# A change to a kernel

A Trainium2 kernel in raw Bass. Each change is traced through the code before it is run; then its result is given, and at the end why.

## The inputs

From the reference program:

~~~python
kernel_name = 'mk_macaron_d1_jaxref_r8_69a1c3'
~~~

The reference program's inputs, by name, type and shape:

~~~text
L0_attn_x: float32 [4, 1024, 128]
L0_attn_Wq: float32 [128, 128]
L0_attn_bq: float32 [128]
L0_attn_Wk: float32 [128, 128]
L0_attn_bk: float32 [128]
L0_attn_Wv: float32 [128, 128]
L0_attn_bv: float32 [128]
L0_attn_Wq2: float32 [128, 128]
L0_attn_bq2: float32 [128]
L0_attn_Wk2: float32 [128, 128]
L0_attn_bk2: float32 [128]
L0_attn_Wv2: float32 [128, 128]
L0_attn_bv2: float32 [128]
L0_attn_Wo: float32 [128, 128]
L0_attn_bo: float32 [128]
L0_attn_gamma: float32 [128]
L0_attn_beta: float32 [128]
L0_ffn_gate_w: float32 [8, 128]
L0_ffn_w1: float32 [8, 128, 512]
L0_ffn_b1: float32 [8, 512]
L0_ffn_w2: float32 [8, 512, 128]
L0_ffn_b2: float32 [8, 128]
~~~

## The kernel

This version passes the check below.

~~~python
from contextlib import ExitStack
import concourse.bass as bass
from concourse import mybir
P = 128
B, L, D = 4, 1024, 128
E, F, TOPK = 8, 512, 2
H, DH = 16, 8
J = L // P
NC = TOPK * J
FC = F // P
NT = (L * TOPK - E) // P + E
SLOTS = NT * P
NTP = NT + 2
XS = 16.0
EPS_FFN, EPS_ATTN_OUT, EPS_QK = 1e-5, 1e-3, 1e-6
ALU = mybir.AluOpType
ACT = mybir.ActivationFunctionType
AX = mybir.AxisListType.X
F32, F16, I32 = mybir.dt.float32, mybir.dt.float16, mybir.dt.int32
U32, U8 = mybir.dt.uint32, mybir.dt.uint8
HALF = 2
RMAX = bass.bass_isa.ReduceOp.max
def macaron(nc, A_x, Wq, bq, Wk, bk, Wv, bv, Wq2, bq2, Wk2, bk2, Wv2, bv2, Wo, bo, gamma, beta,
            gate_w, w1, b1, w2, b2, out):
    with ExitStack() as ctx:
        def sb(name, shape, dt=F32):
            return ctx.enter_context(nc.sbuf_tensor(name, shape, dt))
        def ps(name, shape, dt=F32):
            return ctx.enter_context(nc.psum_tensor(name, shape, dt))
        def sem(name):
            return ctx.enter_context(nc.semaphore(name))
        s_x_in = sem("x_in")
        s_w1_in = sem("w1_in")
        s_w2_in = sem("w2_in")
        s_b1_in = sem("b1_in")
        s_b2_in = sem("b2_in")
        s_gate_in = sem("gate_in")
        s_wqkv_in = sem("wqkv_in")
        s_wqkv2_in = sem("wqkv2_in")
        s_wo_in = sem("wo_in")
        s_bcol_in = sem("bcol_in")
        s_brow_in = sem("brow_in")
        s_zero_set = sem("zero_set")
        s_xs_zeroed = sem("xs_zeroed")
        s_consts = sem("consts")
        s_dve_order = sem("dve_order")
        s_absmax = sem("absmax")
        s_absmax_all = sem("absmax_all")
        s_scales = sem("scales")
        s_w1_hi = sem("w1_hi")
        s_w2_hi = sem("w2_hi")
        s_w1_lo = sem("w1_lo")
        s_w2_lo = sem("w2_lo")
        s_b1_hi = sem("b1_hi")
        s_b1_lo = sem("b1_lo")
        s_sel16 = sem("sel16")
        s_b2_zero = sem("b2_zero")
        s_gate_ps = sem("gate_ps")
        s_gate_sb = sem("gate_sb")
        s_wT_ps = sem("wT_ps")
        s_wT_sb = sem("wT_sb")
        s_wf_ps = sem("wf_ps")
        s_wf_sb = sem("wf_sb")
        s_bf_ps = sem("bf_ps")
        s_bf_sb = sem("bf_sb")
        s_ln_stats = sem("ln_stats")
        s_xn = sem("xn")
        s_xhi = sem("xhi")
        s_xs_rows = sem("xs_rows")
        s_xnT_ps = sem("xnT_ps")
        s_xnT_sb = sem("xnT_sb")
        s_logits = sem("logits")
        s_zs = sem("zs")
        s_ez = sem("ez")
        s_e2 = sem("e2")
        s_z2 = sem("z2")
        s_tile_counts = sem("tile_counts")
        s_prefix = sem("prefix")
        s_eids = sem("eids")
        s_gates = sem("gates")
        s_gT_ps = sem("gT_ps")
        s_gT_sb = sem("gT_sb")
        s_b2_ps = sem("b2_ps")
        s_b2_added = sem("b2_added")
        s_pos = sem("pos")
        s_xT_ps = sem("xT_ps")
        s_xT_sb = sem("xT_sb")
        s_h_ps = sem("h_ps")
        s_h_hi = sem("h_hi")
        s_h_lo = sem("h_lo")
        s_y_ps = sem("y_ps")
        s_y_sb = sem("y_sb")
        s_y_stored = sem("y_stored")
        s_gathered = sem("gathered")
        s_comb = sem("comb")
        s_xa = sem("xa")
        s_xaT_ps = sem("xaT_ps")
        s_xaT_sb = sem("xaT_sb")
        s_v_ps = sem("v_ps")
        s_v_sb = sem("v_sb")
        s_q_ps = sem("q_ps")
        s_k_ps = sem("k_ps")
        s_zq = sem("zq")
        s_zk = sem("zk")
        s_eq = sem("eq")
        s_ek = sem("ek")
        s_fq = sem("fq")
        s_fk = sem("fk")
        s_s_ps = sem("s_ps")
        s_s_sb = sem("s_sb")
        s_o_ps = sem("o_ps")
        s_o_sb = sem("o_sb")
        s_oT_ps = sem("oT_ps")
        s_oT_sb = sem("oT_sb")
        s_wo_ps = sem("wo_ps")
        s_yn = sem("yn")
        s_x2 = sem("x2")
        s_out_stored = sem("out_stored")
        scattered = [sem(f"scattered{b}") for b in range(B)]
        slots_in = [[sem(f"slots_in{i}{k}") for k in "abc"] for i in range(2)]
        xs_dram = [nc.dram_tensor(f"xs_dram{b}", [SLOTS, 2 * D], F16).ap() for b in range(B)]
        y_dram = [nc.dram_tensor(f"y_dram{b}", [SLOTS, D], F32).ap() for b in range(B)]
        x = sb("x", [P, B * J, D])
        w1_bytes = sb("w1_bytes", [P, E * 2 * F * HALF], U8)
        w2_bytes = sb("w2_bytes", [P, E * 2 * F * HALF], U8)
        w1s, w2s = w1_bytes[:].bitcast(F16), w2_bytes[:].bitcast(F16)
        wraw = sb("wraw", [P, E * F])
        wraw2 = sb("wraw2", [P, E * F])
        b1raw = sb("b1raw", [40, F])
        b1s = sb("b1s", [P, F], F16)
        b1h = sb("b1h", [40, F], F16)
        sel_bytes = sb("sel_bytes", [P, E * P * HALF], U8)
        sel = sel_bytes[:].bitcast(F16)
        b2bd = sb("b2bd", [P, J * D])
        gate_sb = sb("gate_sb", [E, D])
        gateT = sb("gateT", [P, E])
        wq_sb = sb("wq_sb", [P, 3, D])
        wqT = sb("wqT", [P, 3, D])
        wq2_sb = sb("wq2_sb", [P, 3, D])
        wf = sb("wf", [P, 3, D])
        wo_sb = sb("wo_sb", [P, D])
        bcol = sb("bcol", [P, 4])
        brow = sb("brow", [P, 5, D])
        bfold = sb("bfold", [P, 2, D])
        bvcol = sb("bvcol", [P, 1])
        amax = sb("amax", [P, 4])
        amax_all = sb("amax_all", [P, 4])
        scl = sb("scl", [P, 8])
        ident = sb("ident", [P, P])
        ident16 = sb("ident16", [P, P], F16)
        tri = sb("tri", [P, P])
        ones = sb("ones", [P, P])
        headmask = sb("headmask", [P, P])
        rev = sb("rev", [P, E])
        thr = sb("thr", [P, J])
        tnum = sb("tnum", [P, NTP])
        keep = sb("keep", [P, B * E * NC])
        z0 = sb("z0", [P, 64])
        st = sb("st", [P, B * J, 6])
        lnw = sb("lnw", [P, 8, B * J])
        lni = sb("lni", [P, B * J], I32)
        xn = sb("xn", [P, 2, J, D])
        xnT = sb("xnT", [P, L])
        xs = sb("xs", [P, B * J, 2 * D], F16)
        zl = sb("zl", [P, 4, B * J, E])
        small = sb("small", [P, 8, B * J])
        masks = sb("masks", [P, B, E, NC])
        incl = sb("incl", [P, B, E, NC])
        mpos = sb("mpos", [P, B, E, NC])
        cnt = sb("cnt", [P, 6, B, E])
        cmp = sb("cmp", [P, B, E, J])
        cmpt = sb("cmpt", [1, B, NTP, E])
        eidf = sb("eidf", [1, B, NTP])
        eidw = sb("eidw", [1, B, NT])
        eids = sb("eids", [1, 2 * B * NT], I32)
        posf = sb("posf", [P, 3, B, NC], I32)
        posr = sb("posr", [P, B, NC])
        rows = sb("rows", [P, 2 * B, NC], I32)
        g12 = sb("g12", [P, 2 * B, NC])
        gT = sb("gT", [P, 2, P])
        xsort = [sb(f"xsort{i}", [P, NT, 2 * D], F16) for i in range(2)]
        xT = sb("xT", [P, 2, 2 * P], F16)
        hh = sb("hh", [P, 2, F], F16)
        hl = sb("hl", [P, 2, F], F16)
        yall = sb("yall", [P, NT, D])
        yg = wraw2[:, 0:NC * D].rearrange("p (c d) -> p c d", c=NC)
        qk = wraw2[:, NC * D:].rearrange("p (i j d) -> p i j d", i=2, j=J)
        xaT, vT = wraw[:, 0:L], wraw[:, L:2 * L]
        tmp = wraw[:, 2 * L:].rearrange("p (i j d) -> p i j d", i=2, j=J)
        sbd = sb("sbd", [P, P])
        qks = sb("qks", [P, J, H])
        rq = sb("rq", [P, J, H])
        LB = [ps(f"LB{i}", [P, 512]) for i in range(4)]
        xTp = ps("xTp", [P, 1024], F16)
        hp = [ps(f"hp{i}", [P, 512]) for i in range(2)]
        yp = ps("yp", [P, 512])
        def xb(b):
            return x[:, b * J:(b + 1) * J, :]
        def lb3(i):
            return LB[i][:, :].rearrange("p (j d) -> p j d", j=4)
        PLAN = [("R", 0, [0, 1, 2, 3]), ("C", 0), ("C", 1), ("C", 2), ("M", 0), ("M", 1), ("R", 1, [0, 1]),
                ("C", 3), ("C", 4), ("M", 2), ("M", 3), ("R", 1, [2, 3]), ("C", 5), ("F", 0), ("C", 6),
                ("F", 1), ("C", 7), ("F", 2), ("F", 3)]
        SPLIT = [(0, 5), (5, 13), (13, NT)]
        def r_index(f, bs):
            return 0 if f == 0 else 1 + bs[0] // 2
        def stats_count(kind, f, bs):
            n = 0
            for job in PLAN:
                if job[0] == "R":
                    n += 1
                    if kind == "R" and (f, bs) == job[1:]:
                        return n
                if job[0] == "M":
                    if kind == "M" and f == job[1]:
                        return n + 1 + bs
                    n += 2
        def steps(engine, first, two_steps, step):
            first()
            step(0, 0)
            with engine.Fori(1, NT - 3, 2) as t:
                two_steps(t)
            two_steps(NT - 2)
        def beyond(t):
            return isinstance(t, int) and t >= NT
        block = ctx.enter_context(nc.Block())
        @block.sync
        def _(sp):
            for b in range(B):
                sp.dma_start(xb(b), A_x[b].rearrange("(p j) h -> p j h", j=J)).then_inc(s_x_in, 16)
            sp.dma_start(gate_sb[:], gate_w).then_inc(s_gate_in, 16)
            sp.dma_start(wraw[:].rearrange("p (e f) -> p e f", e=E), w1.rearrange("e p f -> p e f")).then_inc(s_w1_in, 16)
            for r in (0, 32):
                sp.dma_start(b1raw[r:r + E, :], b1).then_inc(s_b1_in, 16)
            sp.dma_start(wraw2[:].rearrange("p (e c d) -> p e c d", e=E, c=FC),
                         w2.rearrange("e (c p) d -> p e c d", p=P)).then_inc(s_w2_in, 16)
            def load_slots(i):
                sp.wait_ge(scattered[i % B], 16 * NC * (i // B + 1))
                if i >= 2:
                    sp.wait_ge(s_xT_ps, NT * (i - 1))
                else:
                    sp.wait_ge(s_xs_zeroed, 16 * B)
                src = xs_dram[i % B].rearrange("(p t) c -> p t c", t=NT)
                for (lo, hi), landed in zip(SPLIT, slots_in[i % 2]):
                    sp.dma_start(xsort[i % 2][:, lo:hi, :], src[:, lo:hi, :]).then_inc(landed, 16)
            def store_slots(i):
                dst = y_dram[i % B].rearrange("(p t) c -> p t c", t=NT)
                for lo, hi in SPLIT:
                    sp.wait_ge(s_y_sb, NT * i + hi)
                    sp.dma_start(dst[:, lo:hi, :], yall[:, lo:hi, :]).then_inc(s_y_stored, 16)
            load_slots(0)
            load_slots(1)
            for i in range(2 * B):
                store_slots(i)
                if i + 2 < 2 * B:
                    load_slots(i + 2)
            for b in range(B):
                sp.wait_ge(s_comb, B + b + 1)
                sp.dma_start(out[b].rearrange("(p j) h -> p j h", j=J), xb(b)).then_inc(s_out_stored, 16)
            sp.wait_ge(s_out_stored, 16 * B)
        @block.gpsimd
        def _(pool):
            g = nc.gpsimd
            n = 0
            def order(ins):
                nonlocal n
                n += 1
                ins.then_inc(s_consts, 1)
                pool.wait_ge(s_consts, n)
            order(g.memset(ones[:], 1.0))
            order(g.affine_select(ident[:], ones[:], [[-1, P]], ALU.is_equal, 0.0, base=0, channel_multiplier=1))
            order(g.affine_select(tri[:], ones[:], [[1, P]], ALU.is_gt, 0.0, base=0, channel_multiplier=-1))
            hm = headmask[:].rearrange("p (h e) -> p h e", e=DH)
            order(g.affine_select(hm, ones[:].rearrange("p (h e) -> p h e", e=DH), [[-DH, H], [0, DH]], ALU.is_ge, 0.0,
                                  base=0, channel_multiplier=1))
            order(g.affine_select(hm, hm, [[DH, H], [0, DH]], ALU.is_ge, 0.0, base=DH - 1, channel_multiplier=-1))
            order(g.iota(rev[:], [[-1, E]], base=E, channel_multiplier=0, allow_small_or_imprecise_dtypes=True))
            order(g.iota(thr[:], [[P, J]], base=0, channel_multiplier=0, allow_small_or_imprecise_dtypes=True))
            order(g.iota(tnum[:], [[1, NTP]], base=0, channel_multiplier=0, allow_small_or_imprecise_dtypes=True))
            order(g.memset(keep[:], 1.0))
            order(g.memset(keep[:].rearrange("p (g c) -> p g c", c=NC)[:, :, 0:1], 0.0))
            pool.wait_ge(s_zero_set, 1)
            for b in range(B):
                pool.dma_start(xs_dram[b].rearrange("(p t) c -> p t c", t=NT), xsort[0][:]).then_inc(s_xs_zeroed, 16)
            pool.wait_ge(s_b2_zero, 1)
            for r in range(2):
                for j in range(J):
                    k = r * 64 + j * E
                    pool.dma_start(b2bd[k:k + E, j * D:(j + 1) * D], b2).then_inc(s_b2_in, 16)
            pool.wait_ge(s_absmax, 1)
            g.partition_all_reduce(amax_all[:, 0:2], amax[:, 0:2], P, RMAX).then_inc(s_absmax_all, 1)
            pool.wait_ge(s_absmax, 2)
            g.partition_all_reduce(amax_all[:, 2:3], amax[:, 2:3], P, RMAX).then_inc(s_absmax_all, 1)
            def scatter(i):
                b = i % B
                pool.wait_ge(s_pos, i + 1)
                pool.wait_ge(s_xs_rows, i + 1)
                if i == 0:
                    pool.wait_ge(s_xs_zeroed, 16 * B)
                for c in range(NC):
                    g.indirect_dma_start(
                        out=xs_dram[b], out_offset=bass.IndirectOffsetOnAxis(ap=rows[:, i, c:c + 1], axis=0),
                        in_=xs[:, b * J + c % J, :], in_offset=None).then_inc(scattered[b], 16)
            def gather(i):
                b = i % B
                pool.wait_ge(s_y_stored, 16 * len(SPLIT) * (i + 1))
                if i:
                    pool.wait_ge(s_comb, i)
                for c in range(NC):
                    g.indirect_dma_start(
                        out=yg[:, c, :], out_offset=None, in_=y_dram[b],
                        in_offset=bass.IndirectOffsetOnAxis(ap=rows[:, i, c:c + 1], axis=0)).then_inc(s_gathered, 16)
            for i in range(B):
                scatter(i)
            gather(0)
            gather(1)
            scatter(4)
            scatter(5)
            gather(2)
            gather(3)
            scatter(6)
            scatter(7)
            for i in range(B, 2 * B):
                gather(i)
        @block.tensor
        def _(pe):
            mm, tr = nc.tensor.matmul, nc.tensor.transpose
            def setup():
                pe.wait_ge(s_consts, 10)
                pe.wait_ge(s_gate_in, 16)
                tr(LB[0][:, 0:E], gate_sb[:], ident[0:E, 0:E]).then_inc(s_gate_ps, 1)
            def fold():
                pe.wait_ge(s_wqkv_in, 16 * 3)
                for i in range(3):
                    last = tr(LB[1][:, i * D:(i + 1) * D], wq_sb[:, i, :], ident[:])
                last.then_inc(s_wT_ps, 1)
                pe.wait_ge(s_wT_sb, 1)
                pe.wait_ge(s_wqkv2_in, 16 * 3)
                for i in range(3):
                    last = mm(LB[1][:, i * D:(i + 1) * D], wqT[:, i, :], wq2_sb[:, i, :], start=True, stop=True)
                last.then_inc(s_wf_ps, 1)
            def fold_biases():
                pe.wait_ge(s_bcol_in, 16 * 4)
                for i in range(2):
                    mm(LB[3][:, i * D:(i + 1) * D], bcol[:, i:i + 1].broadcast_to([P, P]), wq2_sb[:, i, :], start=True, stop=True)
                mm(LB[3][:, 2 * D:2 * D + 1], wq2_sb[:, 2, :], bcol[:, 2:3], start=True, stop=True).then_inc(s_bf_ps, 1)
            def route(f, bs):
                for b in bs:
                    i = f * B + b
                    pe.wait_ge(s_xn, i + 1)
                    if i:
                        pe.wait_ge(s_xnT_sb, i)
                    if i == 0:
                        pe.wait_ge(s_gate_sb, 1)
                    if i == 1:
                        pe.wait_ge(s_wf_sb, 1)
                    if b == bs[0] and f:
                        pe.wait_ge(s_x2, bs[-1] + 1)
                    for j in range(J):
                        last = tr(LB[j // 4][:, (j % 4) * P:(j % 4 + 1) * P], xn[:, b % 2, j, :], ident[:])
                    last.then_inc(s_xnT_ps, 1)
                    pe.wait_ge(s_xnT_sb, i + 1)
                    for j in range(J):
                        last = mm(LB[2][:, (b * J + j) * E:(b * J + j + 1) * E], xnT[:, j * P:(j + 1) * P], gateT[:],
                                  start=True, stop=True)
                    last.then_inc(s_logits, 1)
                    if i == 0:
                        fold()
                q = r_index(f, bs)
                pe.wait_ge(s_tile_counts, q + 1)
                for k, lhs in enumerate((tri, ones)):
                    for b in bs:
                        last = mm(LB[3][:, (k * B + b) * E:(k * B + b + 1) * E], lhs[:], incl[:, b, :, NC - 1],
                                  start=True, stop=True)
                last.then_inc(s_prefix, 1)
                pe.wait_ge(s_gates, q + 1)
                pe.wait_ge(s_eids, q + 1)
                for h in range(len(bs) // 2):
                    b = bs[2 * h]
                    last = tr(LB[3][:, h * P:(h + 1) * P], zl[:, 3, b * J:(b + 2) * J, :].rearrange("p j e -> p (j e)"), ident[:])
                last.then_inc(s_gT_ps, 1)
                pe.wait_ge(s_gT_sb, q + 1)
                if f == 0:
                    pe.wait_ge(s_b2_in, 16 * 2 * J)
                for b in bs:
                    h, r = (b - bs[0]) // 2, 64 * (b % 2)
                    if b != bs[0]:
                        pe.wait_ge(s_b2_added, f * B + b)
                    for k in range(2):
                        last = mm(LB[k][:], gT[r:r + 64, h, :], b2bd[r:r + 64, k * 512:(k + 1) * 512], start=True, stop=True)
                    last.then_inc(s_b2_ps, 1)
                if f == 0:
                    fold_biases()
            def ffn(i):
                g0 = i * NT
                slots = xsort[i % 2][:].rearrange("p t c -> p (t c)")
                def experts(t):
                    word = pe.value_load(eids[0:1, bass.ds(t + g0, 1)])
                    return [pe.snap(w % E) for w in (word, word // E, word // (E * E))]
                def slot_rows(t):
                    return [slots[:, bass.ds(t * (2 * D) + k * D, D)] for k in range(2)]
                def weights(table, e):
                    pick = sel_bytes[:, bass.ds(e * (P * HALF), P * HALF)].bitcast(F16)
                    return pick, [[table[:, bass.ds(e * (2 * F * HALF) + (part * F + c * P) * HALF, P * HALF)].bitcast(F16)
                                   for part in range(2)] for c in range(FC)]
                def address(aps, stationary):
                    for ap in aps:
                        pe.lower_ap(ap, for_matmul_weights=stationary)
                def turn(t, src):
                    for k in range(2):
                        last = tr(xTp[:, k * P:(k + 1) * P], src[k], ident16[:])
                    last.then_inc(s_xT_ps, 1)
                def up(t, p, pick, w, src):
                    pe.wait_ge(s_xT_sb, t + (g0 + 1))
                    hi, lo = xT[:, p, 0:P], xT[:, p, P:2 * P]
                    for c, (wh, wl) in enumerate(w):
                        o = hp[p][:, c * P:(c + 1) * P]
                        mm(o, b1s[:, c * P:(c + 1) * P], pick, start=True, stop=False)
                        mm(o, wh, hi, start=False, stop=False)
                        mm(o, wh, lo, start=False, stop=False)
                        last = mm(o, wl, hi, start=False, stop=True)
                        if c == 0 and not beyond(t + 1):
                            turn(t + 1, src)
                    last.then_inc(s_h_ps, 1)
                def down(t, p, w):
                    pe.wait_ge(s_h_lo, t + (g0 + 1))
                    if not (isinstance(t, int) and t + g0 == 0):
                        pe.wait_ge(s_y_sb, t + g0)
                    for c, (wh, wl) in enumerate(w):
                        h1, h2 = hh[:, p, c * P:(c + 1) * P], hl[:, p, c * P:(c + 1) * P]
                        mm(yp[:, 0:D], h1, wh, start=(c == 0), stop=False)
                        mm(yp[:, 0:D], h1, wl, start=False, stop=False)
                        last = mm(yp[:, 0:D], h2, wh, start=False, stop=(c == FC - 1))
                    last.then_inc(s_y_ps, 1)
                def one_step(t, p, e_now, e_next):
                    if not beyond(t + 1):
                        pick, w1e = weights(w1_bytes, e_next)
                        address([part for chunk in w1e for part in chunk], True)
                        address([pick], False)
                    src = slot_rows(t + 2) if not beyond(t + 2) else []
                    address(src, True)
                    if not beyond(t + 1):
                        up(t + 1, 1 - p, pick, w1e, src)
                    _, w2e = weights(w2_bytes, e_now)
                    address([part for chunk in w2e for part in chunk], False)
                    down(t, p, w2e)
                def step(t, p):
                    e = experts(t)
                    one_step(t, p, e[0], e[1])
                def two_steps(t):
                    e = experts(t)
                    one_step(t, 1, e[0], e[1])
                    one_step(t + 1, 0, e[1], e[2])
                def first():
                    pe.wait_ge(s_eids, 1 if i < B else (2 if i < 6 else 3))
                    if i == 0:
                        pe.wait_ge(s_w1_hi, 1)
                        pe.wait_ge(s_w1_lo, 1)
                        pe.wait_ge(s_b1_lo, 1)
                        pe.wait_ge(s_sel16, 1)
                    for landed in slots_in[i % 2]:
                        pe.wait_ge(landed, 16 * (i // 2 + 1))
                    turn(0, slot_rows(0))
                    up(0, 0, *weights(w1_bytes, experts(0)[0]), slot_rows(1))
                    if i == 0:
                        pe.wait_ge(s_w2_hi, 1)
                        pe.wait_ge(s_w2_lo, 1)
                steps(pe, first, two_steps, step)
            def attend(b):
                pe.wait_ge(s_xa, b + 1)
                for j in range(J):
                    last = tr(LB[j // 4][:, (j % 4) * P:(j % 4 + 1) * P], tmp[:, 0, j, :], ident[:])
                last.then_inc(s_xaT_ps, 1)
                pe.wait_ge(s_xaT_sb, b + 1)
                for k in range(2):
                    last = mm(LB[k][:], wf[:, 2, :], xaT[:, k * 512:(k + 1) * 512], start=True, stop=True)
                last.then_inc(s_v_ps, 1)
                for j in range(J):
                    last = mm(LB[2 + j // 4][:, (j % 4) * D:(j % 4 + 1) * D], xaT[:, j * P:(j + 1) * P], wf[:, 1, :],
                              start=True, stop=True)
                last.then_inc(s_k_ps, 1)
                pe.wait_ge(s_v_sb, b + 1)
                for j in range(J):
                    last = mm(LB[j // 4][:, (j % 4) * D:(j % 4 + 1) * D], xaT[:, j * P:(j + 1) * P], wf[:, 0, :],
                              start=True, stop=True)
                last.then_inc(s_q_ps, 1)
                pe.wait_ge(s_zk, b + 1)
                pe.wait_ge(s_fq, b + 1)
                pe.wait_ge(s_fk, b + 1)
                for j in range(J):
                    last = mm(LB[2][:, 0:P], qk[:, 1, j, :], qk[:, 0, j, :], start=(j == 0), stop=(j == J - 1))
                last.then_inc(s_s_ps, 1)
                pe.wait_ge(s_s_sb, b + 1)
                for j in range(J):
                    last = mm(LB[j // 4][:, (j % 4) * D:(j % 4 + 1) * D], vT[:, j * P:(j + 1) * P], sbd[:], start=True, stop=True)
                last.then_inc(s_o_ps, 1)
                pe.wait_ge(s_o_sb, b + 1)
                for j in range(J):
                    last = tr(LB[j // 4][:, (j % 4) * P:(j % 4 + 1) * P], tmp[:, 1, j, :], ident[:])
                last.then_inc(s_oT_ps, 1)
                pe.wait_ge(s_oT_sb, b + 1)
                for j in range(J):
                    last = mm(LB[2 + j // 4][:, (j % 4) * D:(j % 4 + 1) * D], xaT[:, j * P:(j + 1) * P], wo_sb[:], start=True, stop=True)
                last.then_inc(s_wo_ps, 1)
            setup()
            for job in PLAN:
                if job[0] == "R":
                    route(job[1], job[2])
                elif job[0] == "C":
                    ffn(job[1])
                elif job[0] == "M":
                    if job[1] == 0:
                        pe.wait_ge(s_wf_sb, 1)
                        pe.wait_ge(s_bf_sb, 1)
                        pe.wait_ge(s_wo_in, 16)
                        pe.wait_ge(s_b2_added, B)
                    attend(job[1])
        @block.scalar
        def _(act):
            a = nc.scalar.activation
            def setup():
                for i, w in enumerate((Wq, Wk, Wv)):
                    act.dma_start(wq_sb[:, i, :], w).then_inc(s_wqkv_in, 16)
                for i, w in enumerate((Wq2, Wk2, Wv2)):
                    act.dma_start(wq2_sb[:, i, :], w).then_inc(s_wqkv2_in, 16)
                act.dma_start(wo_sb[:], Wo).then_inc(s_wo_in, 16)
                for i, v in enumerate((bq, bk, bv, bv2)):
                    act.dma_start(bcol[:, i:i + 1], v.rearrange("(p a) -> p a", a=1)).then_inc(s_bcol_in, 16)
                for i, v in enumerate((bq2, bk2, bo, gamma, beta)):
                    act.dma_start(brow[:, i, :], v.rearrange("(a d) -> a d", a=1).broadcast_to([P, D])).then_inc(s_brow_in, 16)
                act.wait_ge(s_gate_ps, 1)
                a(gateT[:], LB[0][:, 0:E], ACT.Copy).then_inc(s_gate_sb, 1)
            def fold():
                act.wait_ge(s_wT_ps, 1)
                a(wqT[:].rearrange("p i d -> p (i d)"), LB[1][:, 0:3 * D], ACT.Copy).then_inc(s_wT_sb, 1)
                act.wait_ge(s_wf_ps, 1)
                a(wf[:].rearrange("p i d -> p (i d)"), LB[1][:, 0:3 * D], ACT.Copy).then_inc(s_wf_sb, 1)
            def split_weights():
                act.wait_ge(s_scales, 1)
                act.wait_ge(s_w1_in, 16)
                a(w1s.rearrange("p (e k f) -> p e k f", e=E, k=2)[:, :, 0, :], wraw[:].rearrange("p (e f) -> p e f", e=E),
                  ACT.Copy, scale=scl[:, 0:1]).then_inc(s_w1_hi, 1)
                act.wait_ge(s_b1_in, 32)
                a(b1s[0:E, :], b1raw[0:E, :], ACT.Copy, scale=scl[0:E, 2:3])
                a(b1h[32:40, :], b1raw[32:40, :], ACT.Copy, scale=scl[32:40, 2:3]).then_inc(s_b1_hi, 1)
                act.wait_ge(s_scales, 2)
                act.wait_ge(s_w2_in, 16)
                a(w2s.rearrange("p (e k f) -> p e k f", e=E, k=2)[:, :, 0, :], wraw2[:].rearrange("p (e f) -> p e f", e=E),
                  ACT.Copy, scale=scl[:, 1:2]).then_inc(s_w2_hi, 1)
            def normalise(dst, src, lo, last_sem):
                for j in range(J):
                    last = a(dst[:, j, :], src[:, j, :], ACT.Identity, scale=lnw[:, 5, lo + j:lo + j + 1],
                             bias=lnw[:, 6, lo + j:lo + j + 1])
                last.then_inc(last_sem, 1)
            def evacuate(dst, banks, sem):
                for k in range(2):
                    last = a(dst[:, k * 512:(k + 1) * 512], LB[banks + k][:], ACT.Copy)
                last.then_inc(sem, 1)
            def route(f, bs):
                q = r_index(f, bs)
                act.wait_ge(s_ln_stats, stats_count("R", f, bs))
                for b in bs:
                    i = f * B + b
                    if i >= 2:
                        act.wait_ge(s_xnT_ps, i - 1)
                        act.wait_ge(s_xs_rows, i - 1)
                    normalise(xn[:, b % 2], xb(b), b * J, s_xn)
                    act.wait_ge(s_xn, i + 1)
                    if f:
                        act.wait_ge(scattered[b], 16 * NC)
                    a(xs[:, b * J:(b + 1) * J, 0:D], xn[:, b % 2], ACT.Copy, scale=XS).then_inc(s_xhi, 1)
                    act.wait_ge(s_xnT_ps, i + 1)
                    if i:
                        act.wait_ge(s_logits, i)
                    evacuate(xnT, 0, s_xnT_sb)
                    if i == 0:
                        fold()
                if f == 0:
                    split_weights()
                act.wait_ge(s_zs, q + 1)
                lo, hi = bs[0] * J, (bs[-1] + 1) * J
                a(zl[:, 1, lo:hi, :], zl[:, 0, lo:hi, :], ACT.Exp).then_inc(s_ez, 1)
                act.wait_ge(s_z2, q + 1)
                a(small[:, 3, lo:hi], small[:, 2, lo:hi], ACT.Exp).then_inc(s_e2, 1)
                act.wait_ge(s_gT_ps, q + 1)
                n = len(bs) // 2 * P
                a(gT[:].rearrange("p h t -> p (h t)")[:, 0:n], LB[3][:, 0:n], ACT.Copy).then_inc(s_gT_sb, 1)
            def ffn(i):
                g0 = i * NT
                results = yall[:].rearrange("p t c -> p (t c)")
                def high(t, p):
                    act.wait_ge(s_h_ps, t + (g0 + 1))
                    a(hh[:, p, :], hp[p][:], ACT.Relu).then_inc(s_h_hi, 1)
                def result(t):
                    act.wait_ge(s_y_ps, t + (g0 + 1))
                    if isinstance(t, int) and t == 0 and i:
                        act.wait_ge(s_y_stored, 16 * len(SPLIT) * i)
                    a(results[:, bass.ds(t * D, D)], yp[:, 0:D], ACT.Copy).then_inc(s_y_sb, 1)
                def step(t, p):
                    if not beyond(t + 1):
                        high(t + 1, 1 - p)
                    result(t)
                def two_steps(t):
                    step(t, 1)
                    step(t + 1, 0)
                steps(act, lambda: high(0, 0), two_steps, step)
            def attend(b):
                act.wait_ge(s_ln_stats, stats_count("M", b, 0))
                normalise(tmp[:, 0], xb(b), b * J, s_xa)
                act.wait_ge(s_xaT_ps, b + 1)
                evacuate(xaT, 0, s_xaT_sb)
                act.wait_ge(s_v_ps, b + 1)
                if b == 0:
                    act.wait_ge(s_bf_sb, 1)
                for k in range(2):
                    last = a(vT[:, k * 512:(k + 1) * 512], LB[k][:], ACT.Identity, bias=bvcol[:])
                last.then_inc(s_v_sb, 1)
                act.wait_ge(s_zk, b + 1)
                a(xn[:, 1], xn[:, 1], ACT.Exp).then_inc(s_ek, 1)
                act.wait_ge(s_zq, b + 1)
                a(xn[:, 0], xn[:, 0], ACT.Exp).then_inc(s_eq, 1)
                act.wait_ge(s_oT_ps, b + 1)
                evacuate(xaT, 0, s_oT_sb)
                act.wait_ge(s_ln_stats, stats_count("M", b, 1))
                normalise(tmp[:, 1], qk[:, 0], b * J, s_yn)
            setup()
            for job in PLAN:
                if job[0] == "R":
                    route(job[1], job[2])
                elif job[0] == "C":
                    ffn(job[1])
                elif job[0] == "M":
                    attend(job[1])
        @block.vector
        def _(dve):
            v = nc.vector
            n = 0
            def link(ins):
                nonlocal n
                n += 1
                ins.then_inc(s_dve_order, 1)
                dve.wait_ge(s_dve_order, n)
            def setup():
                v.memset(xsort[0][:].rearrange("p t c -> p (t c)").bitcast(U32), 0).then_inc(s_zero_set, 1)
                v.memset(b2bd[:], 0.0).then_inc(s_b2_zero, 1)
                link(v.memset(b1s[:].bitcast(U32), 0))
                v.memset(amax[:], 0.0)
                dve.wait_ge(s_consts, 10)
                link(v.tensor_copy(ident16[:], ident[:]))
                v.tensor_tensor(sel.rearrange("p (e t) -> p e t", e=E), ident16[:, 0:E].unsqueeze(2).broadcast_to([P, E, P]),
                                ident16[:, 32:32 + E].unsqueeze(2).broadcast_to([P, E, P]), ALU.add).then_inc(s_sel16, 1)
            def weight_scales():
                dve.wait_ge(s_w1_in, 16)
                v.tensor_reduce(amax[:, 0:1], wraw[:], AX, ALU.max, apply_absolute_value=True)
                dve.wait_ge(s_b1_in, 32)
                v.tensor_reduce(amax[0:E, 1:2], b1raw[0:E, :], AX, ALU.max, apply_absolute_value=True).then_inc(s_absmax, 1)
                dve.wait_ge(s_absmax_all, 1)
                link(v.scalar_tensor_tensor(scl[:, 4:5], amax_all[:, 0:1], float(D), amax_all[:, 1:2], ALU.mult, ALU.max))
                power(4, 0, 2.0 ** 8)
                v.tensor_scalar(scl[:, 2:3], scl[:, 0:1], XS, None, ALU.mult).then_inc(s_scales, 1)
            def power(src, dst, by):
                link(v.tensor_scalar(scl[:, src:src + 1], scl[:, src:src + 1], 1e-30, 1e30, ALU.max, ALU.min))
                bits = scl[:].bitcast(U32)
                link(v.tensor_scalar(bits[:, src:src + 1], bits[:, src:src + 1], 0x7F800000, 0x7F800000,
                                     ALU.bitwise_and, ALU.bitwise_xor))
                link(v.tensor_scalar(scl[:, dst:dst + 1], scl[:, src:src + 1], by, None, ALU.mult))
            def weight_lows():
                dve.wait_ge(s_w1_hi, 1)
                w = w1s.rearrange("p (e k f) -> p e k f", e=E, k=2)
                raw = wraw[:].rearrange("p (e f) -> p e f", e=E)
                v.scalar_tensor_tensor(w[:, :, 1, :], raw, scl[:, 0:1], w[:, :, 0, :], ALU.mult, ALU.subtract).then_inc(s_w1_lo, 1)
                dve.wait_ge(s_b1_hi, 1)
                v.scalar_tensor_tensor(b1s[32:40, :], b1raw[32:40, :], scl[32:40, 2:3], b1h[32:40, :], ALU.mult,
                                       ALU.subtract).then_inc(s_b1_lo, 1)
                dve.wait_ge(s_w2_in, 16)
                v.tensor_reduce(amax[:, 2:3], wraw2[:], AX, ALU.max, apply_absolute_value=True).then_inc(s_absmax, 1)
                dve.wait_ge(s_absmax_all, 2)
                link(v.tensor_copy(scl[:, 5:6], amax_all[:, 2:3]))
                power(5, 1, 2.0 ** 12)
                link(v.tensor_tensor(scl[:, 6:7], scl[:, 1:2], scl[:, 2:3], ALU.mult))
                link(v.reciprocal(scl[:, 3:4], scl[:, 6:7]))
                v.tensor_scalar(scl[:, 3:4], scl[:, 3:4], 0.5, None, ALU.mult).then_inc(s_scales, 1)
                dve.wait_ge(s_w2_hi, 1)
                w = w2s.rearrange("p (e k f) -> p e k f", e=E, k=2)
                raw = wraw2[:].rearrange("p (e f) -> p e f", e=E)
                v.scalar_tensor_tensor(w[:, :, 1, :], raw, scl[:, 1:2], w[:, :, 0, :], ALU.mult, ALU.subtract).then_inc(s_w2_lo, 1)
            def statistics(src, lo, m, eps):
                for j in range(m):
                    last = v.bn_stats(st[:, lo + j, :], src[:, j, :])
                link(last)
                W = [lnw[:, k, lo:lo + m] for k in range(8)]
                me, qe, mo, qo = (st[:, lo:lo + m, k] for k in (1, 2, 4, 5))
                v.tensor_tensor(W[1], qe, qo, ALU.add)
                v.tensor_tensor(W[2], me, mo, ALU.add)
                link(v.tensor_tensor(W[0], me, mo, ALU.subtract))
                link(v.scalar_tensor_tensor(W[0], W[0], float(D // 4), W[0], ALU.mult, ALU.mult))
                link(v.tensor_tensor(W[0], W[0], W[1], ALU.add))
                link(v.tensor_scalar(W[0], W[0], 1.0 / D, eps, ALU.mult, ALU.add))
                ib = lni[:, lo:lo + m]
                link(v.tensor_scalar(ib, W[0].bitcast(I32), 1, None, ALU.logical_shift_right))
                link(v.tensor_scalar(W[5].bitcast(I32), ib, -1.0, float(0x5F3759DF), ALU.mult, ALU.add))
                for _ in range(3):
                    link(v.scalar_tensor_tensor(W[3], W[5], -0.5, W[5], ALU.mult, ALU.mult))
                    link(v.tensor_tensor(W[3], W[3], W[0], ALU.mult))
                    link(v.scalar_tensor_tensor(W[5], W[3], 1.5, W[5], ALU.add, ALU.mult))
                v.scalar_tensor_tensor(W[6], W[2], -0.5, W[5], ALU.mult, ALU.mult).then_inc(s_ln_stats, 1)
            def rowsplit(f, b):
                i = f * B + b
                dve.wait_ge(s_xhi, i + 1)
                dst = xs[:, b * J:(b + 1) * J, :]
                v.scalar_tensor_tensor(dst[:, :, D:2 * D], xn[:, b % 2], XS, dst[:, :, 0:D], ALU.mult,
                                       ALU.subtract).then_inc(s_xs_rows, 1)
            def route(f, bs):
                q, nb = r_index(f, bs), len(bs)
                lo, hi, m = bs[0] * J, (bs[-1] + 1) * J, nb * J
                b0, b1_ = bs[0], bs[-1] + 1
                if f == 0:
                    dve.wait_ge(s_x_in, 16 * B)
                statistics(x[:, lo:hi, :], lo, m, EPS_FFN)
                if f == 0:
                    weight_scales()
                for b in bs:
                    rowsplit(f, b)
                if f == 0:
                    weight_lows()
                Z, EZ, T, G = (zl[:, k, lo:hi, :] for k in range(4))
                m1, s1, m2, e2, c1, rs, g1, c2 = (small[:, k, lo:hi] for k in range(8))
                def each(a):
                    return a.unsqueeze(2).broadcast_to([P, m, E])
                revb = rev[:].unsqueeze(1).broadcast_to([P, m, E])
                dve.wait_ge(s_logits, f * B + bs[-1] + 1)
                lg = LB[2][:, lo * E:hi * E].rearrange("p (j e) -> p j e", e=E)
                link(v.tensor_reduce(m1, lg, AX, ALU.max))
                v.tensor_tensor(Z, lg, each(m1), ALU.subtract).then_inc(s_zs, 1)
                dve.wait_ge(s_zs, q + 1)
                def first_of(eqm, k):
                    link(v.tensor_tensor(eqm, eqm, revb, ALU.mult))
                    link(v.tensor_reduce(c1, eqm, AX, ALU.max))
                    for b in bs:
                        r = slice((b - b0) * J, (b - b0 + 1) * J)
                        mk = masks[:, b, :, k * J:(k + 1) * J].rearrange("p e j -> p j e")
                        last = v.tensor_tensor(mk, eqm[:, r, :], each(c1)[:, r, :], ALU.is_equal)
                    link(last)
                def mask(b, k):
                    return masks[:, b, :, k * J:(k + 1) * J].rearrange("p e j -> p j e")
                link(v.tensor_scalar(T, Z, 0.0, None, ALU.is_ge))
                first_of(T, 0)
                for b in bs:
                    r = slice((b - b0) * J, (b - b0 + 1) * J)
                    last = v.scalar_tensor_tensor(T[:, r, :], mask(b, 0), -3.0e38, Z[:, r, :], ALU.mult, ALU.add)
                link(last)
                v.tensor_reduce(m2, T, AX, ALU.max).then_inc(s_z2, 1)
                dve.wait_ge(s_z2, q + 1)
                link(v.tensor_tensor(T, T, each(m2), ALU.is_equal))
                first_of(T, 1)
                mf, inf, kf = (t[:].rearrange("p b e c -> p (b e c)") for t in (masks, incl, masks))
                w0, w1_ = b0 * E * NC, b1_ * E * NC
                v.tensor_tensor_scan(inf[:, w0:w1_], keep[:, 0:w1_ - w0], mf[:, w0:w1_], 0.0, ALU.mult, ALU.add)\
                    .then_inc(s_tile_counts, 1)
                dve.wait_ge(s_ez, q + 1)
                link(v.tensor_reduce(s1, EZ, AX, ALU.add))
                link(v.reciprocal(rs, s1))
                link(v.tensor_scalar(s1, rs, 0.5, None, ALU.mult))
                dve.wait_ge(s_e2, q + 1)
                link(v.tensor_tensor(e2, e2, s1, ALU.mult))
                for b in bs:
                    r = slice((b - b0) * J, (b - b0 + 1) * J)
                    i = f * B + b
                    v.tensor_tensor(G[:, r, :], mask(b, 0), each(s1)[:, r, :], ALU.mult)
                    v.tensor_tensor(T[:, r, :], mask(b, 1), each(e2)[:, r, :], ALU.mult)
                    v.tensor_scalar(g12[:, i, 0:J], s1[:, r], scl[:, 3:4], 2.0, ALU.mult, ALU.mult)
                    last = v.tensor_scalar(g12[:, i, J:NC], e2[:, r], scl[:, 3:4], 2.0, ALU.mult, ALU.mult)
                link(last)
                v.tensor_tensor(G, G, T, ALU.add).then_inc(s_gates, 1)
                dve.wait_ge(s_prefix, q + 1)
                C = [cnt[:, k, b0:b1_, :] for k in range(6)]
                base = LB[3][:, b0 * E:b1_ * E].rearrange("p (b e) -> p b e", e=E)
                total = LB[3][:, (B + b0) * E:(B + b1_) * E].rearrange("p (b e) -> p b e", e=E)
                v.tensor_copy(C[4], base)
                cm = cmp[:, b0:b1_, :, :]
                for b in bs:
                    last = v.tensor_tensor(cmp[:, b], total[:, b - b0, :].unsqueeze(2).broadcast_to([P, E, J]),
                                           thr[:].unsqueeze(1).broadcast_to([P, E, J]), ALU.is_gt)
                link(last)
                link(v.tensor_reduce(C[0].rearrange("p b e -> p (b e)"), cm.rearrange("p b e k -> p (b e) k"), AX, ALU.add))
                for b in bs:
                    last = v.tensor_tensor_scan(cnt[:, 1, b, :], ones[:, 0:E], cnt[:, 0, b, :], 0.0, ALU.mult, ALU.add)
                link(last)
                link(v.scalar_tensor_tensor(C[2], C[0], -float(P), C[4], ALU.mult, ALU.add))
                link(v.scalar_tensor_tensor(C[3], C[1], float(P), C[2], ALU.mult, ALU.add))
                for b in bs:
                    last = v.tensor_tensor(cmpt[:, b], cnt[0:1, 1, b, :].unsqueeze(1).broadcast_to([1, NTP, E]),
                                           tnum[0:1, :].unsqueeze(2).broadcast_to([1, NTP, E]), ALU.is_le)
                link(last)
                link(v.tensor_reduce(eidf[:, b0:b1_, :].rearrange("p b t -> p (b t)"),
                                     cmpt[:, b0:b1_].rearrange("p b t e -> p (b t) e"), AX, ALU.add))
                ef, ew = eidf[:, b0:b1_, :], eidw[:, b0:b1_, :]
                link(v.tensor_scalar(ef, ef, float(E - 1), None, ALU.min))
                link(v.scalar_tensor_tensor(ew, ef[:, :, 2:NT + 2], float(E), ef[:, :, 1:NT + 1], ALU.mult, ALU.add))
                e0 = (f * B + b0) * NT
                v.scalar_tensor_tensor(eids[:, e0:e0 + nb * NT].rearrange("p (b t) -> p b t", b=nb), ew, float(E),
                                       ef[:, :, 0:NT], ALU.mult, ALU.add).then_inc(s_eids, 1)
                for b in bs:
                    i = f * B + b
                    link(v.tensor_tensor(mpos[:, b], incl[:, b], cnt[:, 3, b, :].unsqueeze(2).broadcast_to([P, E, NC]), ALU.add))
                    link(v.tensor_tensor(mpos[:, b], mpos[:, b], masks[:, b], ALU.mult))
                    link(v.tensor_reduce(posr[:, b, :], mpos[:, b].rearrange("p e c -> p c e"), AX, ALU.add))
                    link(v.tensor_scalar(posf[:, 0, b, :], posr[:, b, :], -1.0, float(SLOTS - 1), ALU.add, ALU.min))
                    v.tensor_scalar(posf[:, 1, b, :], posf[:, 0, b, :], 7, None, ALU.logical_shift_right)
                    link(v.tensor_scalar(posf[:, 2, b, :], posf[:, 0, b, :], P - 1, None, ALU.bitwise_and))
                    v.scalar_tensor_tensor(rows[:, i, :], posf[:, 2, b, :], float(NT), posf[:, 1, b, :], ALU.mult,
                                           ALU.add).then_inc(s_pos, 1)
                for b in bs:
                    i = f * B + b
                    dve.wait_ge(s_b2_ps, i + 1)
                    for k in range(2):
                        last = v.tensor_tensor(xb(b)[:, 4 * k:4 * k + 4, :], xb(b)[:, 4 * k:4 * k + 4, :], lb3(k), ALU.add)
                    last.then_inc(s_b2_added, 1)
            def ffn(i):
                g0 = i * NT
                def columns(t, p):
                    dve.wait_ge(s_xT_ps, t + (g0 + 1))
                    v.tensor_copy(xT[:, p, :], xTp[:, 0:2 * P]).then_inc(s_xT_sb, 1)
                def low(t, p):
                    dve.wait_ge(s_h_hi, t + (g0 + 1))
                    v.scalar_tensor_tensor(hl[:, p, :], hp[p][:], 0.0, hh[:, p, :], ALU.max, ALU.subtract).then_inc(s_h_lo, 1)
                def first():
                    columns(0, 0)
                    columns(1, 1)
                    low(0, 0)
                def step(t, p):
                    if not beyond(t + 2):
                        columns(t + 2, p)
                    if not beyond(t + 1):
                        low(t + 1, 1 - p)
                def two_steps(t):
                    step(t, 1)
                    step(t + 1, 0)
                steps(dve, first, two_steps, step)
            def combine(i, done=None):
                b = i % B
                dve.wait_ge(s_gathered, 16 * NC * (i + 1))
                for k in range(TOPK):
                    for j in range(J):
                        c = k * J + j
                        last = v.scalar_tensor_tensor(xb(b)[:, j, :], yg[:, c, :], g12[:, i, c:c + 1], xb(b)[:, j, :],
                                                      ALU.mult, ALU.add)
                    if k == 0:
                        link(last)
                last.then_inc(s_comb, 1)
                dve.wait_ge(s_comb, i + 1)
            def attend(b):
                combine(b)
                statistics(xb(b), b * J, J, EPS_FFN)
                for i, ready, bank, zsem in ((1, s_k_ps, 2, s_zk), (0, s_q_ps, 0, s_zq)):
                    dve.wait_ge(ready, b + 1)
                    for k in range(2):
                        last = v.tensor_tensor(qk[:, i, 4 * k:4 * k + 4, :], lb3(bank + k),
                                               bfold[:, i, :].unsqueeze(1).broadcast_to([P, 4, D]), ALU.add)
                    link(last)
                    v.tensor_scalar(xn[:, i], qk[:, i], 0.0, None, ALU.min).then_inc(zsem, 1)
                for i, ready, fsem in ((1, s_ek, s_fk), (0, s_eq, s_fq)):
                    dve.wait_ge(ready, b + 1)
                    v.scalar_tensor_tensor(qk[:, i], qk[:, i], 0.0, xn[:, i], ALU.max, ALU.add).then_inc(fsem, 1)
                dve.wait_ge(s_fq, b + 1)
                dve.wait_ge(s_fk, b + 1)
                link(v.tensor_tensor(tmp[:, 1], qk[:, 0], qk[:, 1], ALU.mult))
                link(v.tensor_reduce(qks[:], tmp[:, 1].rearrange("p j (h e) -> p j h e", e=DH), AX, ALU.add))
                link(v.tensor_scalar(qks[:], qks[:], EPS_QK, None, ALU.add))
                link(v.reciprocal(rq[:], qks[:]))
                dve.wait_ge(s_s_ps, b + 1)
                v.tensor_tensor(sbd[:], LB[2][:, 0:P], headmask[:], ALU.mult).then_inc(s_s_sb, 1)
                bob, betab, gammab = (brow[:, k, :].unsqueeze(1).broadcast_to([P, J, D]) for k in (2, 4, 3))
                v.tensor_tensor(tmp[:, 0], tmp[:, 0], bob, ALU.add)
                link(v.tensor_tensor(xb(b), xb(b), betab, ALU.add))
                dve.wait_ge(s_o_ps, b + 1)
                for k in range(2):
                    last = v.tensor_tensor(tmp[:, 1, 4 * k:4 * k + 4, :].rearrange("p j (h e) -> p (j h) e", e=DH),
                                           LB[k][:].rearrange("p (g e) -> p g e", e=DH),
                                           rq[:, 4 * k:4 * k + 4, :].rearrange("p j h -> p (j h)").unsqueeze(2)
                                           .broadcast_to([P, 4 * H, DH]), ALU.mult)
                last.then_inc(s_o_sb, 1)
                dve.wait_ge(s_wo_ps, b + 1)
                for k in range(2):
                    last = v.tensor_tensor(qk[:, 0, 4 * k:4 * k + 4, :], lb3(2 + k), tmp[:, 0, 4 * k:4 * k + 4, :], ALU.add)
                link(last)
                statistics(qk[:, 0], b * J, J, EPS_ATTN_OUT)
                dve.wait_ge(s_yn, b + 1)
                link(v.tensor_tensor(tmp[:, 1], tmp[:, 1], gammab, ALU.mult))
                v.tensor_tensor(xb(b), xb(b), tmp[:, 1], ALU.add).then_inc(s_x2, 1)
                dve.wait_ge(s_x2, b + 1)
            def finish(b):
                combine(B + b)
            def fold_biases():
                dve.wait_ge(s_brow_in, 16 * 5)
                dve.wait_ge(s_bf_ps, 1)
                v.tensor_tensor(bvcol[:], LB[3][:, 2 * D:2 * D + 1], bcol[:, 3:4], ALU.add)
                v.tensor_tensor(bfold[:], LB[3][:, 0:2 * D].rearrange("p (i d) -> p i d", i=2), brow[:, 0:2, :], ALU.add)\
                    .then_inc(s_bf_sb, 1)
            setup()
            for job in PLAN:
                if job[0] == "R":
                    route(job[1], job[2])
                    if job[1] == 0:
                        fold_biases()
                elif job[0] == "C":
                    ffn(job[1])
                elif job[0] == "M":
                    attend(job[1])
                else:
                    finish(job[1])
def kernel(**inputs):
    import numpy as _np
    import concourse.bacc as _bacc
    from concourse import mybir as _mybir
    from concourse.bass_utils import run_bass_kernel_spmd as _run
    names = ["L0_attn_" + n for n in ("x", "Wq", "bq", "Wk", "bk", "Wv", "bv", "Wq2", "bq2", "Wk2", "bk2", "Wv2", "bv2",
                                      "Wo", "bo", "gamma", "beta")]
    names += ["L0_ffn_" + n for n in ("gate_w", "w1", "b1", "w2", "b2")]
    nc = _bacc.Bacc("TRN2", target_bir_lowering=False, num_devices=1)
    arrays, args = {}, []
    for name in names:
        a = _np.ascontiguousarray(inputs[name])
        arrays[f"in_{name}_dram"] = a
        args.append(nc.dram_tensor(f"in_{name}_dram", a.shape, _mybir.dt.from_np(a.dtype), kind="ExternalInput").ap())
    args.append(nc.dram_tensor("out_dram", (B, L, D), _mybir.dt.float32, kind="ExternalOutput").ap())
    macaron(nc, *args)
    r = _run(nc, [arrays], core_ids=[0])
    return r.results[0]["out_dram"]
~~~

## The check

Each version is built for the chip and then run in the instruction-level simulator with its race detector on. The run must end, and the outputs must be finite and agree with the reference within bounds. A version can fail by a data race, a semaphore race, a deadlock, NaN or inf, wrong values, a read of memory that it has not written, or a refusal by the build. The simulator fills memory that was never written with NaN and refuses most reads of bytes that still belong to an earlier tile. The race detector takes semaphore waits and drains, with what follows from them, as order. Queue order serves between TensorE's matmuls and transposes, except in the row-tile case below; on another engine it does not order a compute instruction's write after an earlier compute instruction's read, whatever the distance. It also counts as data races, when nothing orders them, two engines on one PSUM bank and 32-partition quadrant, reads included; two matmuls from different row tiles of one tiling mode into one bank and quadrant; and two Pool instructions in which different Q7 cores both read or both write the same 16 partitions, the cores being counted from each operand's start partition. A wait on an engine's compute instruction covers its earlier compute instructions. Most reads of SBUF or PSUM bytes last written under another tensor's name are refused, padding included.

## Change 1, to the kernel above

~~~diff
--- before.py
+++ after.py
@@ -325,6 +325,7 @@
         @block.tensor
         def _(pe):
             mm, tr = nc.tensor.matmul, nc.tensor.transpose
+            word = pe.alloc_register("experts_of_tiles")
             def setup():
                 pe.wait_ge(s_consts, 10)
                 pe.wait_ge(s_gate_in, 16)
@@ -394,9 +395,11 @@
             def ffn(i):
                 g0 = i * NT
                 slots = xsort[i % 2][:].rearrange("p t c -> p (t c)")
-                def experts(t):
-                    word = pe.value_load(eids[0:1, bass.ds(t + g0, 1)])
-                    return [pe.snap(w % E) for w in (word, word // E, word // (E * E))]
+                def fetch(t):
+                    pe.reg_load(word, eids[0:1, bass.ds(t + g0, 1)])
+                def experts():
+                    w = pe.snap(word)
+                    return [pe.snap(q % E) for q in (w, w // E, w // (E * E))]
                 def slot_rows(t):
                     return [slots[:, bass.ds(t * (2 * D) + k * D, D)] for k in range(2)]
                 def weights(table, e):
@@ -423,14 +426,16 @@
                             turn(t + 1, src)
                     last.then_inc(s_h_ps, 1)
                 def down(t, p, w):
-                    pe.wait_ge(s_h_lo, t + (g0 + 1))
-                    if not (isinstance(t, int) and t + g0 == 0):
+                    if isinstance(t, int) and t + g0 == 0:
+                        pe.wait_ge(s_h_hi, 1)
+                    else:
                         pe.wait_ge(s_y_sb, t + g0)
                     for c, (wh, wl) in enumerate(w):
-                        h1, h2 = hh[:, p, c * P:(c + 1) * P], hl[:, p, c * P:(c + 1) * P]
-                        mm(yp[:, 0:D], h1, wh, start=(c == 0), stop=False)
-                        mm(yp[:, 0:D], h1, wl, start=False, stop=False)
-                        last = mm(yp[:, 0:D], h2, wh, start=False, stop=(c == FC - 1))
+                        for part in (wh, wl):
+                            mm(yp[:, 0:D], hh[:, p, c * P:(c + 1) * P], part, start=(c == 0 and part is wh), stop=False)
+                    pe.wait_ge(s_h_lo, t + (g0 + 1))
+                    for c, (wh, wl) in enumerate(w):
+                        last = mm(yp[:, 0:D], hl[:, p, c * P:(c + 1) * P], wh, start=False, stop=(c == FC - 1))
                     last.then_inc(s_y_ps, 1)
                 def one_step(t, p, e_now, e_next):
                     if not beyond(t + 1):
@@ -445,11 +450,14 @@
                     address([part for chunk in w2e for part in chunk], False)
                     down(t, p, w2e)
                 def step(t, p):
-                    e = experts(t)
+                    e = experts()
+                    fetch(t + 1)
                     one_step(t, p, e[0], e[1])
                 def two_steps(t):
-                    e = experts(t)
+                    e = experts()
                     one_step(t, 1, e[0], e[1])
+                    if not beyond(t + 2):
+                        fetch(t + 2)
                     one_step(t + 1, 0, e[1], e[2])
                 def first():
                     pe.wait_ge(s_eids, 1 if i < B else (2 if i < 6 else 3))
@@ -461,7 +469,8 @@
                     for landed in slots_in[i % 2]:
                         pe.wait_ge(landed, 16 * (i // 2 + 1))
                     turn(0, slot_rows(0))
-                    up(0, 0, *weights(w1_bytes, experts(0)[0]), slot_rows(1))
+                    fetch(0)
+                    up(0, 0, *weights(w1_bytes, experts()[0]), slot_rows(1))
                     if i == 0:
                         pe.wait_ge(s_w2_hi, 1)
                         pe.wait_ge(s_w2_lo, 1)
~~~

### Trace

1. Hunks in order.
 - (a) `word = pe.alloc_register("experts_of_tiles")`: one lasting TensorE register.
 - (b) `experts(t)` becomes `fetch(t)`, a `reg_load` from `eids`, plus `experts()`, which snaps `word` and three quotients modulo E.
 - (c) `down`: the `s_h_lo` wait moves behind the matmuls on `hh`. Ahead of them stands `s_h_hi >= 1` when `t + g0 == 0`, otherwise `s_y_sb >= t + g0`. Bank `yp` and buffers `hh`, `hl` are touched.
 - (d) `step` and `two_steps` fetch the following word early.
 - (e) `first` does `fetch(0)` and then `experts()`.

2. Constants. NT = 2040 // 128 + 8 = 15 + 8 = 23. `steps` runs `first()`, `step(0, 0)`, the loop t = 1, 3, ..., 19, then `two_steps(21)`. In pass i, g0 = 23i.

3. Does the register hold the right word at each use?
 - `first` fetches word g0 and uses e[0]. `step(0, 0)` snaps the same word, giving tiles 0 and 1, then does `fetch(1)`.
 - Trip t = 1 snaps word 1 (tiles 1, 2, 3), runs tile 1, does `fetch(3)`, then runs tile 2 with e[1], e[2].
 - Trip t = 11 snaps word 11 and fetches 13. Trip t = 19 fetches 21.
 - `two_steps(21)` snaps 21; `beyond(23)` is true, so nothing is fetched. Its second half has `beyond(t + 1)` true, so e[2] goes unused.
 - The next pass begins with `fetch(0)` at its own g0. The indices agree.

4. Can the early `fetch` spoil experts still in use? `e[1]` and `e[2]` are results of `pe.snap(q % E)`, computed before `fetch(t + 2)` rewrites `word`. Each new reading goes through `pe.snap(word)`, so no value is built straight from the rewritten register. This closes.

5. Bounds and writers of `eids`. The largest index is 21 + 161 = 182, below 184. Every fetch of a pass stands after the `s_eids` wait in `first`, and later routing writes other columns. No unwritten word is read.

6. Accumulation in `yp`. Only c = 0 with `part is wh` has start set. The order is now four matmuls on `hh`, then four on `hl`: twelve products were issued before as 3 per chunk, and FC = 4 gives 8 on `hh` and 4 on `hl`, so the counts just named per part are corrected to 8 and 4. The total of 12 matches. The stop flag falls on the last one. All write the same 128 columns, so one group is open and the sum is the same but for rounding order.

7. Reuse of `yp`. The first matmul of tile t overwrites what ACT `result` of the preceding tile reads. `pe.wait_ge(s_y_sb, t + g0)` still stands in front; for global tile 0 there is no earlier reader. Closed.

8. Reuse of `hp` and `hl`. Tile t's `low` reads `hp[p]`; the next write of `hp[p]` is `up(t + 2)`, issued after `down(t)`, which still contains the `s_h_lo >= t + g0 + 1` wait. `hl` is read only behind that wait. Closed.

9. What now orders the reads of `hh[:, p]` behind ACT's `high(t)`? ACT's `step(t)` issues `high(t + 1, 1 - p)` and then `result(t)`.
 - Global tile 0: `s_h_hi >= 1` names the write itself.
 - Pass 0, t = 1: `s_y_sb >= 1` needs `result(0)`, issued after `high(1)`. A wait on an engine's compute instruction covers its earlier compute instructions, so it holds.
 - Pass 0, t = 11: `s_y_sb >= 11` needs `result(10)`, after `high(11)`. It holds.
 - Pass 0, t = 22: `s_y_sb >= 22` needs `result(21)`, after `high(22)`. It holds.

10. Does the argument also hold at t = 0 of a later pass? Take i = 1, g0 = 23. The condition `t + g0 == 0` is false, so the wait is `s_y_sb >= 23`. The 23rd increment comes from `result(22)` of pass 0. ACT's tail there is `step(22, 0)`: `beyond(23)` suppresses `high`, leaving `result(22)` alone. Pass 1 then opens with `lambda: high(0, 0)`, issued after that increment. The wait therefore says nothing about the new write of `hh[:, 0, :]`.

11. Could another TensorE wait supply the order? After `up(0, 0, ...)` raises `s_h_ps` to 24, TensorE runs `experts()`, `fetch(1)`, the addressing and `up(1, 1, ...)`. Its only wait is `s_xT_sb >= 25`, met by `columns(1, 1)`. On DVE, `first` issues `columns(0, 0)`, `columns(1, 1)`, then `low(0, 0)`; the `s_h_hi >= 24` wait sits in `low`, behind the increment to 25. The other waits in `first` (`slots_in`, `s_eids`) precede `up(0)`, and ACT's write cannot begin before `s_h_ps` reaches 24. None carries `high(0)`.

12. The `s_h_lo >= 24` wait, which did carry it, now follows the eight matmuls reading `hh[:, 0, :]`. ACT write and TensorE read of the same bytes are thus unordered. The 16 matmuls of `up(1)` may give ACT time to finish, so the values may come out right, but elapsed time is no order. The same occurs at the first tile of the other later passes.

13. Semaphores and progress. `s_h_hi` has one incrementing engine and rises only. `s_h_lo` for tile t depends on `s_h_hi` and `s_h_ps`, both produced before `down(t)`, so the moved wait closes no cycle.

14. Weighing. Register handling, indices, accumulation and PSUM reuse close. The unordered pair on `hh[:, 0, :]` at tile 0 of pass 1 is present on every schedule and is met first. The forecast is a data race reported between ACT's Relu write and TensorE's stationary read in `down`.

Verdict before the run: it fails with a data race (chance of passing: 4 in 100).

### Result

The version failed with a data race.

~~~text
RaceCondition: Single-core race (core 0)
READ(hh) without proper synchronization with prior op WRITE(hh) which is Activation instruction #117, but this READ is only synchronized with Activation instructions through #116.
Prior Instruction I-5226 : ACT Activation wait:S[h_ps]>=24 out=[dt.float16@hh_set:[[1024, 128], [1, 512]]] in=[dt.float32@hp0_set:[[512, 128], [1, 512]], 0, 1, 0] func=ActivationFunctionType.Relu  update:S[h_hi]++1
Current Instruction I-1695 :  PE Matmult wait:S[y_sb]>=23 out=[dt.float32@yp_set:[[512, 128], [1, 128]]] in=[dt.float16@w2_bytes_set:R[PE_tmp_1678][[8192, 128], [1, 128]], dt.float16@hh_set:[[1024, 128], [1, 128]]] start_tensor_calc=True stop_tensor_calc=False tile_size=(128, 128) tile_position=(0, 0) 
~~~

## Trying a fix

Step 10 found this. READ(hh) is a Matmult that waits for `y_sb` >= 23; WRITE(hh) is Activation #117, the Relu behind `h_ps` >= 24. The reader is synchronized only through #116. Tile 0 of every pass needs `s_h_hi >= g0 + 1`.

~~~diff
--- before.py
+++ after.py
@@ -427,6 +427,6 @@
                     last.then_inc(s_h_ps, 1)
                 def down(t, p, w):
-                    if isinstance(t, int) and t + g0 == 0:
-                        pe.wait_ge(s_h_hi, 1)
+                    if isinstance(t, int) and t == 0:
+                        pe.wait_ge(s_h_hi, g0 + 1)
                     else:
                         pe.wait_ge(s_y_sb, t + g0)
~~~

At tile 0 of pass 1 the wait becomes `s_h_hi >= 24`, the increment of the Relu named. ACT issued `result(22)` before it, so the wait also covers the earlier read of `yp`. Each pass adds 23 increments, so `g0 + 1` fits all eight. That Relu needs only `up(0)`, already issued, so no cycle forms. Later tiles keep their `s_y_sb` wait. What remains is a fault hidden behind the first race, such as in the register reload. Chance of passing: 92 in 100.

The patched version passed the check.

The run confirms that tile 0 of all later passes is now ordered; the patched version was not run on a chip. The patch cures the fault and gives up no part of the change, since the wait it adds is on the Relu that the matmuls need. In the forecast, "needs only `up(0)`" is too narrow: ACT also issues `high(0, 0)` behind `result(22)` of the preceding pass, and so behind `down(22)`.

## Why change 1 failed

The rule comes from the check: only semaphore waits and drains, with what follows from them, order ACT's write before TensorE's read. Before the change, the `s_h_lo` wait ahead of the matmuls gave that order, through DVE's own `s_h_hi` wait in `low`.

The Trainium skill, under "Trainium Architecture — The Big Picture", calls unsynchronised access to the same memory a real hazard. A chip lacks this order too and could multiply stale `hh`; the 16 matmuls of `up(1)` may hide it by timing.

The trace in hindsight. Step 10 decided it, and step 11 closed the alternative routes; both hold.

Step 6 is false in "four matmuls on `hh`, then four on `hl`". With FC = 4 and two weight parts there are 8 on `hh` and 4 on `hl`, 12 in all; the step corrects itself.

Step 8 is false at the end of a pass in "the next write of `hp[p]` is `up(t + 2)`". After tile 22 the next write of `hp[0]` is `up(0)` of the next pass, and after tile 21 that of `hp[1]` is its `up(1)`. Both are issued after `down(22)`, so the conclusion stands.

Step 13 is false at tile 0 of a later pass in saying that `s_h_hi` is produced before `down(t)`: by steps 10 to 12 nothing orders it so. ACT's `high(0, 0)` does not wait for that `down(0)`, so the moved wait still closes no cycle.

The patched version keeps the register prefetch and the split accumulation and passes, which settles the doubts about them for the simulator.

To carry over. When a wait is replaced by one on another instruction of the engine that writes the data, compare that engine's issue order at the first tile of each later pass as well as inside the loop. A skewed pipeline that drains between passes can put the awaited instruction before the needed write.
